# A change to a kernel

A Trainium2 kernel in Tile for eight cores. Each change is traced through the code before it is run; then its result is given, and at the end why.

## The inputs

From the reference program:

~~~python
kernel_name = 'mk_xattn_ffn_d2_seqx_r8_51dac0'
~~~

The reference program's inputs, by name, type and shape, before any split over the cores:

~~~text
x: bfloat16 [128, 64, 128]
ctx_1024: bfloat16 [128, 64, 128]
L0_xattn_Wq: bfloat16 [128, 128]
L0_xattn_bq: bfloat16 [128]
L0_xattn_Wk: bfloat16 [128, 128]
L0_xattn_bk: bfloat16 [128]
L0_xattn_Wv: bfloat16 [128, 128]
L0_xattn_bv: bfloat16 [128]
L0_xattn_Wo: bfloat16 [128, 128]
L0_xattn_bo: bfloat16 [128]
L0_xattn_Wg: bfloat16 [128, 1]
L0_xattn_ln_q_g: bfloat16 [128]
L0_xattn_ln_q_b: bfloat16 [128]
L0_xattn_ln_kv_g: bfloat16 [128]
L0_xattn_ln_kv_b: bfloat16 [128]
L0_xattn_ln_o_g: bfloat16 [128]
L0_xattn_ln_o_b: bfloat16 [128]
L0_ffn_w1_w: bfloat16 [512, 128]
L0_ffn_w1_s: bfloat16 [512]
L0_ffn_w2_w: bfloat16 [512, 128]
L0_ffn_w2_s: bfloat16 [512]
L0_ffn_h1_w: bfloat16 [512, 512]
L0_ffn_h1_s: bfloat16 [512]
L0_ffn_h2_w: bfloat16 [512, 512]
L0_ffn_h2_s: bfloat16 [512]
L0_ffn_w3_w: bfloat16 [128, 512]
L0_ffn_w3_s: bfloat16 [128]
L1_xattn_w_q: bfloat16 [128, 128]
L1_xattn_b_q: bfloat16 [128]
L1_xattn_w_k: bfloat16 [128, 128]
L1_xattn_b_k: bfloat16 [128]
L1_xattn_w_v: bfloat16 [128, 128]
L1_xattn_b_v: bfloat16 [128]
L1_xattn_w_o: bfloat16 [128, 128]
L1_xattn_b_o: bfloat16 [128]
L1_ffn_W1: bfloat16 [128, 512]
L1_ffn_b1: bfloat16 [512]
L1_ffn_W2: bfloat16 [512, 128]
L1_ffn_b2: bfloat16 [128]
~~~

## The kernel

This version passes the check below. Parts that the changes do not touch are left out, as marked.

~~~python
import concourse.bass as bass
import concourse.tile as tile
from concourse import mybir
from concourse.masks import make_identity
from concourse.libnrt import PhysicalAddress, get_dma_mask_from_physical
from concourse.replica_groups import logical_to_physical_core_id
BF = mybir.dt.bfloat16
F32 = mybir.dt.float32
I32 = mybir.dt.int32
AF = mybir.ActivationFunctionType
OP = mybir.AluOpType
AX = mybir.AxisListType
EPS = 1e-5
SCALE = 8.0 ** -0.5
def input_shard_spec():
    b = ("core_a", "core_b", "hbm")
    return {"x": (b, None, None), "ctx_1024": (b, None, None)}
class K:
    pass
class Plan:
    SAME = {"V": 0.128, "A": 0.2, "G": 0.1, "P": 0.0}
    CROSS = 0.21
    def __init__(self, slots):
        self.ops, self.ix, self.slots = [], {}, slots
    def op(self, name, eng, dur, deps, fn, table=None, alloc=None, free=None, ready=0.0, bias=0.0):
        assert name not in self.ix, name
        self.ix[name] = len(self.ops)
        self.ops.append(dict(name=name, eng=eng, dur=dur, deps=[self.ix[d] for d in deps], fn=fn, table=table, alloc=alloc,
                             free=[self.ix[f] for f in (free or [])], ready=ready, bias=bias))
    def lat(self, a, b):
        return self.SAME.get(a["eng"], 0.0) if a["eng"] == b["eng"] else self.CROSS
    def schedule(self):
        ops = self.ops
        n = len(ops)
        tail = [0.0] * n
        users = [[] for _ in range(n)]
        for i, o in enumerate(ops):
            for d in o["deps"]:
                users[d].append(i)
        for i in range(n - 1, -1, -1):
            tail[i] = ops[i]["dur"] + max([tail[u] + self.lat(ops[i], ops[u]) for u in users[i]], default=0.0)
        end = [None] * n
        start = [None] * n
        free_at = {}
        table = [None]
        slots = {t: [0.0] * c for t, c in self.slots.items()}
        waiting = [len(o["deps"]) for o in ops]
        ready = {i: ops[i]["ready"] for i in range(n) if not waiting[i]}
        pending = {}
        for i, o in enumerate(ops):
            for f in o["free"]:
                pending[f] = pending.get(f, 0) + 1
        last = {}
        order = []
        while ready:
# ... lines 56 to 70 left out
            for i, r in ready.items():
# ... lines 72 to 78 left out
                if o["table"] and table[0] and o["table"] != table[0] and ops[i0]["table"] in (None, table[0]):
                    continue
                if max(r, free_at.get(eng, 0.0)) <= t0 + 0.05 and tail[i] + o["bias"] > pk:
                    pick, pk = i, tail[i] + o["bias"]
            i = pick
            o = ops[i]
            r = ready.pop(i)
            if o["alloc"] is not None:
                s = slots[o["alloc"]]
                m = min(s)
                s.remove(m)
                r = max(r, m + self.CROSS)
            t = max(r, free_at.get(eng, 0.0))
            if o["table"]:
                if table[0] and o["table"] != table[0]:
# ... lines 94 to 96 left out
            free_at[eng] = end[i]
            order.append(i)
            for f in o["free"]:
                pending[f] -= 1
                last[f] = max(last.get(f, 0.0), end[i])
                if pending[f] == 0:
                    slots[ops[f]["alloc"]].append(last[f])
            for u in users[i]:
                waiting[u] -= 1
                if not waiting[u]:
                    ready[u] = max([ops[u]["ready"]] + [end[d] + self.lat(ops[d], ops[u]) for d in ops[u]["deps"]])
        assert len(order) == n, [o["name"] for i, o in enumerate(ops) if start[i] is None][:20]
        order.sort(key=lambda i: (start[i], i))
        self.start, self.end = start, end
        return order
    def issue(self):
        order = self.schedule()
        for i in order:
            self.ops[i]["fn"]()
def load(tc, ins, k):
    nc = tc.nc
    w = k.wp
    x, ctx = ins["x"], ins["ctx_1024"]
    k.ctx = k.act.tile([128, 8, 128], BF, name="ctx_sb")
    k.x = k.act.tile([128, 8, 128], BF, name="x_sb")
    xv = x.rearrange("(c q t) s d -> c q s t d", c=2, q=2)
    cv = ctx.rearrange("(p b) s d -> (b s) p d", b=2)
    def ld_x(c, eng):
        for q in range(2):
            eng.dma_start(out=k.x[64 * q:64 * q + 64, 4 * c:4 * c + 4], in_=xv[c, q])
    def ld_ctx(c, eng):
        eng.dma_start(out=k.ctx[:, 4 * c:4 * c + 4], in_=cv[:, 4 * c:4 * c + 4])
    def mat(name, key, eng):
        t = w.tile([128, 128], BF, name=name)
        eng.dma_start(out=t[:], in_=ins[key])
        return t
    k.ncol = 0
    k.cols_bf = w.tile([128, 64], BF, name="cols_bf")
    k.cols = w.tile([128, 64], F32, name="cols")
    k.colix = {}
    def col(eng, key, n=1):
        i = k.ncol
        k.ncol += n
        k.colix[key] = i
        src = ins[key]
        if len(src.shape) == 2:
            src = src.rearrange("p o -> (p o)")
        src = src.rearrange("(p c) -> p c", p=128)
        with nc.allow_non_contiguous_dma("small column"):
            eng.dma_start(out=k.cols_bf[:, i:i + n], in_=src)
# ... lines 147 to 149 left out
    k.Wkv0r = w.tile([128, 2, 128], BF, name="Wkv0r")
# ... lines 151 to 158 left out
    k.a1r = k.raw.tile([128, 4, 128], BF, name="a1r")
# ... lines 160 to 167 left out
    def big(name, key, shape, pat, eng, **kw):
        t = k.raw.tile(shape, BF, name=name)
        eng.dma_start(out=t[:], in_=ins[key].rearrange(pat, **kw))
        return t
    k.w1r = big("w1r", "L0_ffn_w1_w", [128, 4, 128], "(p c) i -> p c i", nc.sync, p=128)
    k.w2r = big("w2r", "L0_ffn_w2_w", [128, 4, 128], "(p c) i -> p c i", nc.sync, p=128)
    k.rows = w.tile([1, 3, 128], BF, name="rows")
    k.row4 = {}
    for i, key in enumerate(("L0_xattn_bo", "L1_xattn_b_o")):
        nc.sync.dma_start(out=k.rows[:, i, :], in_=ins[key].rearrange("(o d) -> o d", o=1))
    k.row4[2] = w.tile([1, 128], BF, name="row4_2")
    nc.sync.dma_start(out=k.row4[2][:], in_=ins["L1_ffn_b2"].rearrange("(o d) -> o d", o=1))
    k.go = w.tile([128, 128], BF, name="go")
    k.bo_ln = w.tile([128, 128], BF, name="bo_ln")
    for t, key in ((k.go, "L0_xattn_ln_o_g"), (k.bo_ln, "L0_xattn_ln_o_b")):
        nc.sync.dma_start(out=t[:], in_=ins[key].rearrange("(o d) -> o d", o=1).to_broadcast([128, 128]))
    k.h1r = big("h1r", "L0_ffn_h1_w", [128, 4, 512], "(p c) i -> p c i", nc.sync, p=128)
    k.h2r = big("h2r", "L0_ffn_h2_w", [128, 4, 512], "(p c) i -> p c i", nc.sync, p=128)
    k.w3r = big("w3r", "L0_ffn_w3_w", [128, 512], "o i -> o i", nc.sync)
    k.W1 = w.tile([128, 512], BF, name="W1")
    nc.sync.dma_start(out=k.W1[:], in_=ins["L1_ffn_W1"])
    k.W2 = w.tile([128, 4, 128], BF, name="W2")
    nc.sync.dma_start(out=k.W2[:], in_=ins["L1_ffn_W2"].rearrange("(p c) o -> p c o", p=128))
def consts(tc, k):
    nc = tc.nc
    w = k.wp
    k.ident = w.tile([128, 128], BF, name="ident")
    make_identity(nc, k.ident[:])
    k.cen = w.tile([128, 128], F32, name="cen")
    nc.gpsimd.tensor_scalar(out=k.cen[:], in0=k.ident[:], scalar1=1.0 / 128, scalar2=None, op0=OP.subtract)
    k.ones = w.tile([1, 128], BF, name="ones")
    nc.vector.memset(k.ones[:], 1.0)
    k.mask = w.tile([128, 4], F32, name="mask")
    nc.vector.tensor_reduce(
        out=k.mask[:], in_=k.ident[:].rearrange("p (g j d) -> p j g d", g=4, j=4),
        axis=AX.XY, op=OP.add)
def lazy(S, key, make):
    if key not in S:
        S[key] = make()
    return S[key]
def bc(ap, axis, shape):
    return ap.unsqueeze(axis).to_broadcast(shape)
def plan_prep(tc, k, P):
    nc = tc.nc
    w = k.wp
    flat = lambda t: t[:].rearrange("p a b -> p (a b)")
    k.Wkv0 = w.tile([128, 2, 128], BF, name="Wkv0")
    k.Wk0, k.Wv0 = k.Wkv0[:, 0, :], k.Wkv0[:, 1, :]
    k.Wq0 = w.tile([128, 128], BF, name="Wq0")
    k.Wg = w.tile([128, 1], BF, name="Wg")
    k.cT = k.act.tile([128, 1024], BF, name="cT")
    k.KT = [k.act.tile([128, 1024], BF, name=f"KT{i}") for i in range(2)]
    k.Vf = [k.act.tile([128, 8 * 16 * 2 * 9], BF, name=f"V{i}") for i in range(2)]
    k.V = [v[:].rearrange("p (a h b d) -> p a h b d", a=8, h=16, b=2) for v in k.Vf]
    k.rk = [k.act.tile([128, 4], F32, name=f"rk{c}") for c in range(2)]
    k.rv = [k.act.tile([128, 4], F32, name=f"rv{c}") for c in range(2)]
    S = {}
    def vset(i):
        def f():
            nc.gpsimd.memset(k.Vf[i][:].bitcast(F32), 0.0)
            for b in range(2):
                nc.gpsimd.memset(k.V[i][64 * b:64 * b + 64, :, :, b, 8:9], 1.0)
        return f
# ... lines 231 to 235 left out
    def wq():
        nc.vector.tensor_scalar(out=k.Wq0[:], in0=k.Wq0r[:], scalar1=k.col("L0_xattn_ln_q_g"), scalar2=None, op0=OP.mult)
        nc.vector.tensor_scalar(out=k.Wg[:], in0=k.colb("L0_xattn_Wg"), scalar1=k.col("L0_xattn_ln_q_g"), scalar2=None, op0=OP.mult)
    P.op("wq", "V", 0.3, ["cols0"], wq)
    k.gcen = w.tile([128, 128], BF, name="gcen")
    P.op("gcen", "V", 0.22, ["cols0"], lambda: nc.vector.tensor_scalar(
        out=k.gcen[:], in0=k.cen[:], scalar1=k.col("L0_xattn_ln_kv_g"), scalar2=None, op0=OP.mult))
    def kvw():
        S["kvw"] = k.ps.tile([128, 2, 128], F32, name="kvw", tag="mm")
        nc.tensor.matmul(flat(S["kvw"]), lhsT=k.gcen[:], rhs=flat(k.Wkv0r), start=True, stop=True)
    P.op("kvw", "P", 0.2, ["gcen"], kvw, alloc="mm", ready=6.0)
    P.op("kvwe", "A", 0.264, ["kvw"], lambda: nc.scalar.copy(k.Wkv0[:], S["kvw"][:]), free=["kvw"])
    k.wgb = w.tile([128, 128], BF, name="wgb")
    P.op("wgb", "G", 0.23, [], lambda: nc.gpsimd.tensor_copy(k.wgb[:], k.colb("L0_xattn_Wg").to_broadcast([128, 128])), ready=7.0)
    k.bq0 = w.tile([128, 1], F32, name="bq0")
    k.bv0 = w.tile([128, 1], BF, name="bv0")
    k.gc = w.tile([128, 1], F32, name="gc")
    def bias():
        ps = S["bias"] = k.ps.tile([128, 4], F32, name="bps", tag="mm")
        nc.tensor.matmul(ps[:, 0:1], lhsT=k.Wq0r[:], rhs=k.colb("L0_xattn_ln_q_b"), start=True, stop=True)
        nc.tensor.matmul(ps[:, 1:2], lhsT=k.Wkv0r[:, 1, :], rhs=k.colb("L0_xattn_ln_kv_b"), start=True, stop=True)
        nc.tensor.matmul(ps[:, 2:3], lhsT=k.wgb[:], rhs=k.colb("L0_xattn_ln_q_b"), start=True, stop=True)
    def bias_e():
        ps = S["bias"]
        nc.vector.tensor_tensor(out=k.bq0[:], in0=ps[:, 0:1], in1=k.col("L0_xattn_bq"), op=OP.add)
        nc.vector.tensor_tensor(out=k.bv0[:], in0=ps[:, 1:2], in1=k.col("L0_xattn_bv"), op=OP.add)
        nc.vector.tensor_scalar(out=k.gc[:], in0=ps[:, 2:3], scalar1=0.5, scalar2=None, op0=OP.mult)
    P.op("bias", "P", 0.3, ["wgb"], bias, alloc="mm", ready=8.0)
    P.op("biase", "V", 0.25, ["bias", "cols0"], bias_e, free=["bias"])
    for i in range(2):
        k.row4[i] = w.tile([1, 128], BF, name=f"row4_{i}")
    def row(i):
        def f():
            ps = S["row", i] = k.ps.tile([1, 128], F32, name="rowp", tag="mm")
            nc.tensor.matmul(ps[:], lhsT=(k.bv0[:], k.colb("L1_xattn_b_v"))[i], rhs=(k.Wo0[:], k.a1T[:, 3, :])[i], start=True, stop=False)
            nc.tensor.matmul(ps[:], lhsT=k.ones[:, 0:1], rhs=k.rows[:, i, :], start=False, stop=True)
        return f
    def row_e(i):
        return lambda: nc.vector.tensor_copy(k.row4[i][:], S["row", i][:])
    for c in range(2):
        stats(P, k, tc, f"c{c}", 4, lambda c=c: [k.ctx[:, 4 * c + t, :] for t in range(4)], [], ready=2.9 + 0.8 * c)
        chain(P, k, tc, f"c{c}", 4, [], out=lambda c=c: k.rk[c], mul=8.0, eps=8.0 * EPS)
        P.op(f"rv{c}", "V", 0.08, [f"ch_c{c}"], lambda c=c: nc.vector.tensor_scalar(
            out=k.rv[c][:], in0=k.rk[c][:], scalar1=8.0 ** 0.5, scalar2=None, op0=OP.mult))
        stats(P, k, tc, f"x{c}", 4, lambda c=c: [k.x[:, 4 * c + t, :] for t in range(4)], [], ready=3.0 + 2.5 * c)
        chain(P, k, tc, f"x{c}", 4, [], mul=1.0 + EPS, eps=EPS * EPS)
        def tr(c=c):
            ps = S["ct", c] = k.ps.tile([128, 4, 128], BF, name="ctp", tag="mm")
            for t in range(4):
                nc.tensor.transpose(ps[:, t, :], k.ctx[:, 4 * c + t, :], k.ident[:])
        P.op(f"ct{c}", "P", 0.45, [], tr, alloc="mm", ready=2.9 + 0.8 * c)
        P.op(f"cte{c}", "A", 0.478, [f"ct{c}"], lambda c=c: nc.scalar.copy(k.cT[:, c * 512:(c + 1) * 512], flat(S["ct", c])), free=[f"ct{c}"], ready=5.5)
    for i in range(2):
        for c in range(2):
# ... lines 290 to 294 left out
            def kt(n=n, src=src, Wk=Wk):
                ps = S["kt", n] = k.ps.tile([128, 512], F32, name="ktp", tag="mm")
                nc.tensor.matmul(ps[:], lhsT=Wk(), rhs=src, start=True, stop=True)
            def kte(n=n, i=i, c=c):
                nc.scalar.copy(k.KT[i][:, c * 512:(c + 1) * 512], S["kt", n][:])
            def vm(n=n, src=src, Wv=Wv):
                ps = S["v", n] = k.ps.tile([128, 4, 16, 8], F32, name="vp", tag="mm")
                for t in range(4):
                    nc.tensor.matmul(ps[:, t].rearrange("p a b -> p (a b)"), lhsT=src[:, t * 128:(t + 1) * 128], rhs=Wv(), start=True, stop=True)
            def ve(b, n=n, i=i, c=c):
                ps = S["v", n]
                out = k.V[i][64 * b:64 * b + 64, 4 * c:4 * c + 4, :, b, 0:8]
                if i == 0:
                    nc.vector.tensor_tensor(out=out, in0=ps[64 * b:64 * b + 64],
                                            in1=k.rv[c][64 * b:64 * b + 64].unsqueeze(2).unsqueeze(3).to_broadcast([64, 4, 16, 8]), op=OP.mult)
                else:
                    nc.scalar.copy(out, ps[64 * b:64 * b + 64])
# ... lines 312 to 322 left out
def plan_weights(tc, k, P, S):
# ... lines 324 to 326 left out
    k.a1T = w.tile([128, 4, 128], BF, name="a1T")
    k.w12T = w.tile([128, 2, 512], BF, name="w12T")
    k.h1T = w.tile([128, 4, 512], BF, name="h1T")
    k.h2T = w.tile([128, 4, 512], BF, name="h2T")
    k.w3T = w.tile([128, 4, 128], BF, name="w3T")
    def a1():
        ps = S["a1"] = k.ps.tile([128, 4, 128], BF, name="a1p", tag="mm")
        for j in range(4):
            nc.tensor.transpose(ps[:, j, :], k.a1r[:, j, :], k.ident[:])
# ... lines 336 to 338 left out
    for key, n in (("w1", 4), ("w2", 4), ("h1", 4), ("h2", 4), ("w3", 1)):
        for c in range(n):
            def dg(key=key, c=c):
                d = k.diag[key, c] = k.raw.tile([128, 128], BF, name=f"diag_{key}{c}")
                nc.gpsimd.tensor_scalar(out=d[:], in0=k.ident[:], scalar1=k.col(f"L0_ffn_{key}_s", c), scalar2=None, op0=OP.mult)
            P.op(f"dg_{key}{c}", "G", 0.574, ["cols1"], dg)
    def grp(name, tag, mms, out, deps, ready, dur):
        def f():
            ps = S[name] = (k.big if tag == "big" else k.ps).tile([128, len(mms) * 128], F32, name=name, tag=tag)
            for j, (l, r) in enumerate(mms):
                nc.tensor.matmul(ps[:, j * 128:(j + 1) * 128], lhsT=l, rhs=r(), start=True, stop=True)
        P.op(name, "P", dur, deps, f, alloc=tag, ready=ready)
        P.op(name + "e", "A", 0.05 + 0.107 * len(mms), [name], lambda: nc.scalar.copy(out, S[name][:]), free=[name])
    D = lambda key, c: (lambda: k.diag[key, c][:])
    for i, (r, key) in enumerate(((k.w1r, "w1"), (k.w2r, "w2"))):
        grp(key, "mm", [(r[:, c, :], D(key, c)) for c in range(4)], k.w12T[:, i, :], [f"dg_{key}{c}" for c in range(4)], 10.0, 0.45)
    for r, o, key in ((k.h1r, k.h1T, "h1"), (k.h2r, k.h2T, "h2")):
        for kc in range(0, 4, 2):
            mms = [(r[:, c].rearrange("p (i c) -> p c i", c=4)[:, kc + a], D(key, c)) for a in range(2) for c in range(4)]
            grp(f"{key}_{kc}", "big", mms, o[:, kc:kc + 2, :].rearrange("p a b -> p (a b)"), [f"dg_{key}{c}" for c in range(4)], 14.0, 0.8)
    grp("w3", "mm", [(k.w3r[:].rearrange("p (i c) -> p c i", c=4)[:, c], D("w3", 0)) for c in range(4)], flat(k.w3T), ["dg_w30"], 14.0, 0.45)
def stats(P, k, tc, tag, n, srcs, deps, ready=0.0, free=None):
    nc = tc.nc
    k.st[tag] = k.sm.tile([128, n, 6], F32, name="st_" + tag)
    k.mv[tag] = k.sm.tile([128, n, 2], F32, name="mv_" + tag)
    for t in range(n):
        P.op(f"bs_{tag}_{t}", "V", 0.2, deps, lambda t=t: nc.vector.bn_stats(out=k.st[tag][:, t, :], in_=srcs()[t]), ready=ready, free=free)
        P.op(f"ba_{tag}_{t}", "V", 0.075, [f"bs_{tag}_{t}"], lambda t=t: nc.vector.bn_aggr(out=k.mv[tag][:, t, :], in_=k.st[tag][:, t, :]))
def chain(P, k, tc, tag, n, deps, out=None, mul=1.0, eps=EPS, add=None):
    nc = tc.nc
    v = k.sm.tile([128, n], F32, name="v_" + tag)
    a = k.sm.tile([128, n], F32, name="a_" + tag)
    y = k.sm.tile([128, n], F32, name="y_" + tag)
    k.r[tag] = out() if out else k.sm.tile([128, n], F32, name="r_" + tag)
    mv = k.mv[tag]
    steps = []
    if add is None:
        steps.append(lambda: nc.vector.tensor_scalar(out=v[:], in0=mv[:, :, 1], scalar1=mul, scalar2=eps, op0=OP.mult, op1=OP.add))
    else:
        steps.append(lambda: nc.vector.tensor_tensor(out=v[:], in0=mv[:, :, 1], in1=add(), op=OP.add))
    steps.append(lambda: nc.vector.tensor_scalar(out=y[:].bitcast(I32), in0=v[:].bitcast(I32), scalar1=-0.5, scalar2=float(0x5F1FFFF9),
                                                 op0=OP.mult, op1=OP.add))
    for it, (c1, c2) in enumerate(((-0.703952253, 2.38924456 * 0.703952253), (-0.5, 1.5))):
        o = k.r[tag] if it else y
        steps.append(lambda: nc.vector.tensor_tensor(out=a[:], in0=y[:], in1=y[:], op=OP.mult))
        steps.append(lambda c1=c1: nc.vector.scalar_tensor_tensor(out=a[:], in0=a[:], scalar=c1, in1=v[:], op0=OP.mult, op1=OP.mult))
        steps.append(lambda c2=c2, o=o: nc.vector.scalar_tensor_tensor(out=o[:], in0=a[:], scalar=c2, in1=y[:], op0=OP.add, op1=OP.mult))
    prev = [f"ba_{tag}_{t}" for t in range(n)] + deps
    for i, st in enumerate(steps):
        nm = f"ch_{tag}" if i == len(steps) - 1 else f"ch{i}_{tag}"
        P.op(nm, "V", 0.073, prev, st)
        prev = [nm]
def norm_T(P, k, tc, q, tag, srcs, deps, stag=None, off=0):
    nc = tc.nc
    wk = k.wk[q]
    S = k.S
    stag = stag or tag
    for t in range(2):
        def nm(t=t):
            xn = lazy(S, ("xn", tag), lambda: wk.tile([128, 2, 128], BF, name="xn"))
            nc.vector.tensor_scalar(out=xn[:, t, :], in0=srcs()[t], scalar1=k.mv[stag][:, off + t, 0:1], scalar2=k.r[stag][:, off + t:off + t + 1],
                                    op0=OP.subtract, op1=OP.mult)
        P.op(f"nm_{tag}_{t}", "V", 0.223, [f"ch_{stag}"] + deps, nm)
    def tr():
        S["xt", tag] = k.ps.tile([128, 2, 128], BF, name="xtp", tag="mm")
        for t in range(2):
            nc.tensor.transpose(S["xt", tag][:, t, :], S["xn", tag][:, t, :], k.ident[:])
    P.op(f"tr_{tag}", "P", 0.25, [f"nm_{tag}_0", f"nm_{tag}_1"], tr, alloc="mm")
    def ev():
        k.xT[tag] = wk.tile([128, 256], BF, name="xT")
        nc.vector.tensor_copy(k.xT[tag][:], S["xt", tag][:].rearrange("p t c -> p (t c)"))
    P.op(f"xT_{tag}", "V", 0.198, [f"tr_{tag}"], ev, free=[f"tr_{tag}"])
def attention(P, k, tc, q, L, xtag, Wq, bq, wdeps):
    nc = tc.nc
    wk = k.wk[q]
    S = k.S
    n = f"_{L}{q}"
    c, ml = divmod(q, 2)
    def qm():
        S["q" + n] = k.ps.tile([128, 256], F32, name="qps", tag="mm")
        nc.tensor.matmul(S["q" + n][:], lhsT=Wq(), rhs=k.xT[xtag][:], start=True, stop=True)
    P.op("q" + n, "P", 0.2, [f"xT_{xtag}"] + wdeps, qm, alloc="mm")
    def qe():
        S["qb" + n] = wk.tile([128, 256], BF, name="qb")
        nc.scalar.activation(out=S["qb" + n][:], in_=S["q" + n][:], func=AF.Identity, bias=bq())
    P.op("qe" + n, "A", 0.357, ["q" + n], qe, free=["q" + n])
    for j in range(4):
        def mk(j=j):
            qx = lazy(S, "qx" + n, lambda: wk.tile([128, 4, 256], BF, name="qx"))
            (nc.vector if j < k.nqv else nc.gpsimd).tensor_scalar(out=qx[:, j, :], in0=S["qb" + n][:], scalar1=k.mask[:, j:j + 1], scalar2=None, op0=OP.mult)
        P.op(f"qx{n}_{j}", "V" if j < k.nqv else "G", 0.2 if j < k.nqv else 0.89, ["qe" + n], mk)
    for i in range(2):
        def sm(i=i):
            sp = S["s" + n, i] = k.big.tile([128, 2, 2, 256], F32, name="S", tag="big")
            for pp in range(2):
                p = 4 * c + 2 * pp + ml
                for b in range(2):
                    for j in range(2):
                        g = 2 * i + j
                        q0 = b * 128 + pp * 64
                        nc.tensor.matmul(sp[64 * b:64 * b + 64, j, pp],
                                         lhsT=k.KT[L][32 * g:32 * g + 32, p * 128 + b * 64:p * 128 + b * 64 + 64],
                                         rhs=S["qx" + n][32 * g:32 * g + 32, :, q0:q0 + 64], start=True, stop=True)
        def ex(pp, i=i):
            PT = lazy(S, "pt" + n, lambda: wk.tile([128, 4, 2, 4, 64], BF, name="PT"))
            sv = S["s" + n, i][:].rearrange("p j a (h q) -> p j a h q", h=4)
            if L:
                nc.scalar.activation(out=PT[:, 2 * i:2 * i + 2], in_=sv, func=AF.Exp, scale=SCALE)
            else:
                x = 2 * pp + ml
                nc.scalar.activation(out=PT[:, 2 * i:2 * i + 2, pp], in_=sv[:, :, pp], func=AF.Exp, scale=k.rk[c][:, x:x + 1])
        P.op(f"s{n}_{i}", "P", 0.43, [f"qx{n}_{j}" for j in range(4)] + [f"kte{L}{c}"], sm, alloc="big")
        if L:
            P.op(f"ex{n}_{i}", "A", 0.904, [f"s{n}_{i}"], lambda ex=ex: ex(None), table="exp", free=[f"s{n}_{i}"])
        else:
            P.op(f"ex{n}_{i}", "A", 0.571, [f"s{n}_{i}", f"ch_c{c}"], lambda ex=ex: ex(0), table="exp", free=[f"s{n}_{i}"])
            P.op(f"ex{n}_{i}b", "A", 0.571, [f"s{n}_{i}", f"ch_c{c}"], lambda ex=ex: ex(1), table="exp", free=[f"s{n}_{i}"])
    for i in range(2):
        def av(i=i):
            if i == 0:
                S["o" + n] = k.ps.tile([128, 16, 2, 9], F32, name="O", tag="mm")
            for h in range(8 * i, 8 * i + 8):
                for pp in range(2):
                    nc.tensor.matmul(S["o" + n][64 * pp:64 * pp + 64, h].rearrange("p a b -> p (a b)"), lhsT=S["pt" + n][:, h // 4, pp, h % 4, :],
                                     rhs=k.V[L][:, 4 * c + 2 * pp + ml, h].rearrange("p a b -> p (a b)"), start=True, stop=True)
        e = [f"ex{n}_{i}"] + ([] if L else [f"ex{n}_{i}b"])
        P.op(f"av{n}_{i}", "P", 0.45, e + ([f"av{n}_0"] if i else [f"ve{L}{c}0", f"ve{L}{c}1"]), av, alloc=None if i else "mm")
    def rc():
        S["rs" + n] = wk.tile([128, 16, 2], F32, name="rs")
        nc.vector.reciprocal(out=S["rs" + n][:], in_=S["o" + n][:, :, :, 8])
    P.op(f"rc{n}", "V", 0.265, [f"av{n}_1"], rc)
    def on():
        S["on" + n] = wk.tile([128, 2, 128], BF, name="On")
        nc.vector.tensor_tensor(out=S["on" + n][:].rearrange("p b (h d) -> p b h d", h=16),
                                in0=S["o" + n][:, :, :, 0:8].rearrange("p h b d -> p b h d"),
                                in1=S["rs" + n][:].rearrange("p h b -> p b h").unsqueeze(3).to_broadcast([128, 2, 16, 8]), op=OP.mult)
    P.op(f"on{n}", "V", 0.335, [f"rc{n}"], on, free=[f"av{n}_0"])
    def ot():
        S["ot" + n] = k.ps.tile([128, 2, 128], BF, name="otp", tag="mm")
        for t in range(2):
            nc.tensor.transpose(S["ot" + n][:, t, :], S["on" + n][:, t, :], k.ident[:])
    P.op(f"ot{n}", "P", 0.25, [f"on{n}"], ot, alloc="mm")
    def ote():
        S["oT" + n] = wk.tile([128, 2, 128], BF, name="OT")
        nc.vector.tensor_copy(S["oT" + n][:], S["ot" + n][:])
    P.op(f"ote{n}", "V", 0.198, [f"ot{n}"], ote, free=[f"ot{n}"])
def proj(P, k, tc, q, L, Wo, resid, rdeps):
    nc = tc.nc
    S = k.S
    n = f"_{L}{q}"
    def um():
        u = S["u" + n] = k.ps.tile([128, 2, 128], F32, name="U", tag="mm")
        nc.tensor.matmul(u[:], lhsT=k.ones[:], rhs=bc(k.row4[L][:], 1, [1, 2, 128]), start=True, stop=False)
        if resid:
            nc.tensor.matmul(u[:].rearrange("p t d -> p (t d)"), lhsT=k.ident[:], rhs=resid(), start=False, stop=False)
        for t in range(2):
            nc.tensor.matmul(u[:, t], lhsT=S[f"oT{n}"][:, t, :], rhs=Wo(), start=False, stop=t == 1)
    P.op(f"u{n}", "P", 0.7 if L else 0.5, [f"ote{n}", f"rowe{L}"] + rdeps, um, alloc="mm")
def plan_quad(tc, k, P, q):
    nc = tc.nc
    wk = k.wk[q]
    S = k.S
    c, ml = divmod(q, 2)
    flat = lambda t: t[:].rearrange("p a b -> p (a b)")
    norm_T(P, k, tc, q, f"x_{q}", lambda: [k.x[:, 2 * q + t, :] for t in range(2)], [], stag=f"x{c}", off=2 * ml)
    k.xb[q] = wk.tile([128, 2, 128], BF, name="xb")
    P.op(f"xb{q}", "G", 0.6, [], lambda: nc.gpsimd.tensor_tensor(out=k.xb[q][:], in0=k.x[:, 2 * q:2 * q + 2, :], in1=bc(k.bo_ln[:], 1, [128, 2, 128]), op=OP.add), ready=12.0)
    attention(P, k, tc, q, 0, f"x_{q}", lambda: k.Wq0[:], lambda: k.bq0[:], ["wq", "biase"])
    k.gate[q] = k.sm.tile([128, 2], F32, name=f"gate{q}")
    def gm():
        g = S["g", q] = k.ps.tile([128, 2], F32, name="gps", tag="mm")
        for t in range(2):
            nc.tensor.matmul(g[:, t:t + 1], lhsT=k.xT[f"x_{q}"][:, t * 128:(t + 1) * 128], rhs=k.Wg[:], start=True, stop=True)
    P.op(f"g{q}", "P", 0.1, [f"xT_x_{q}", "wq", "biase"], gm, alloc="mm", bias=-3.0)
    P.op(f"gt{q}", "A", 0.15, [f"g{q}"], lambda: nc.scalar.activation(out=k.gate[q][:], in_=S["g", q][:], func=AF.Tanh, scale=0.5, bias=k.gc[:]), table="exp", free=[f"g{q}"])
    def gv():
        g = k.gate[q]
        nc.gpsimd.tensor_scalar(out=g[:], in0=g[:], scalar1=0.5, scalar2=0.5, op0=OP.mult, op1=OP.add)
        nc.gpsimd.tensor_tensor(out=g[:], in0=g[:], in1=g[:], op=OP.mult)
        nc.gpsimd.tensor_scalar(out=g[:], in0=g[:], scalar1=1.0 / EPS, scalar2=1e-25, op0=OP.mult, op1=OP.max)
    P.op(f"gv{q}", "G", 0.7, [f"gt{q}"], gv)
    P.op(f"gr{q}", "V", 0.1, [f"gv{q}"], lambda: nc.vector.reciprocal(out=k.gate[q][:], in_=k.gate[q][:]))
    proj(P, k, tc, q, 0, lambda: k.Wo0[:], None, [])
    u = f"u_0{q}"
    k.ub[q] = wk.tile([128, 2, 128], BF, name="ub")
    stats(P, k, tc, f"o{q}", 2, lambda: [S[u][:, t] for t in range(2)], [u], free=[u])
    P.op(f"ub{q}", "A", 0.264, [u], lambda: nc.scalar.copy(k.ub[q][:], S[u][:]), free=[u])
    chain(P, k, tc, f"o{q}", 2, [f"gr{q}"], add=lambda: k.gate[q][:])
    k.x1[q] = wk.tile([128, 2, 128], BF, name="x1")
    for t in range(2):
        def nm(t=t):
            lazy(S, ("n1", q), lambda: wk.tile([128, 2, 128], BF, name="n1"))
            nc.vector.tensor_scalar(out=S["n1", q][:, t, :], in0=k.ub[q][:, t, :], scalar1=k.mv[f"o{q}"][:, t, 0:1], scalar2=k.r[f"o{q}"][:, t:t + 1],
                                    op0=OP.subtract, op1=OP.mult)
        P.op(f"nu{q}_{t}", "V", 0.223, [f"ch_o{q}", f"ub{q}"], nm)
    P.op(f"go{q}", "V", 0.22, [f"nu{q}_0", f"nu{q}_1"], lambda: nc.vector.tensor_tensor(
        out=S["n1", q][:], in0=S["n1", q][:], in1=bc(k.go[:], 1, [128, 2, 128]), op=OP.mult))
    P.op(f"x1{q}", "V", 0.22, [f"go{q}", f"xb{q}"], lambda: nc.vector.tensor_tensor(
        out=k.x1[q][:], in0=S["n1", q][:], in1=k.xb[q][:], op=OP.add))
    X1 = lambda: [k.x1[q][:, t, :] for t in range(2)]
    tf = f"f{q}"
    stats(P, k, tc, tf, 2, X1, [f"x1{q}"])
    chain(P, k, tc, tf, 2, [])
    norm_T(P, k, tc, q, tf, X1, [])
    for o in (0, 2):
        def ab(o=o):
            t = S["ab", q, o] = k.big.tile([128, 2, 2, 256], F32, name="ab", tag="big")
            for j in range(2):
                for a in range(2):
                    nc.tensor.matmul(t[:, j, a], lhsT=k.w12T[:, j, (o + a) * 128:(o + a + 1) * 128], rhs=k.xT[tf][:], start=True, stop=True)
        def si(o=o):
            S["sa", q, o] = wk.tile([128, 2, 256], BF, name="sa", bufs=2)
            nc.scalar.activation(out=S["sa", q, o][:], in_=S["ab", q, o][:, 0], func=AF.Silu)
        def hm(o=o):
            lazy(S, ("h", q), lambda: wk.tile([128, 4, 256], BF, name="h"))
            nc.vector.tensor_tensor(out=S["h", q][:, o:o + 2, :], in0=S["ab", q, o][:, 1], in1=S["sa", q, o][:], op=OP.mult)
        P.op(f"ab{q}_{o}", "P", 0.7, [f"xT_{tf}", "w1e", "w2e"], ab, alloc="big")
        P.op(f"si{q}_{o}", "A", 0.478, [f"ab{q}_{o}"], si, table="silu", free=[f"ab{q}_{o}"])
        P.op(f"hm{q}_{o}", "V", 0.602, [f"si{q}_{o}"], hm, free=[f"ab{q}_{o}"])
    prev = [f"hm{q}_0", f"hm{q}_2"]
    src = ("h", q)
    for l, W in ((1, lambda: k.h1T), (2, lambda: k.h2T)):
        def hmm(l=l, W=W, src=src):
            ps = S["gp", q, l] = k.big.tile([128, 4, 256], F32, name="gp", tag="big")
            for o in range(4):
                for kc in range(4):
                    nc.tensor.matmul(ps[:, o], lhsT=W()[:, kc, o * 128:(o + 1) * 128], rhs=S[src][:, kc, :], start=kc == 0, stop=kc == 3)
        def ge(l=l):
            S["gl", q, l] = wk.tile([128, 4, 256], BF, name="gl", bufs=2)
            nc.scalar.activation(out=S["gl", q, l][:], in_=S["gp", q, l][:], func=AF.Gelu)
        P.op(f"h{l}{q}", "P", 2.3, prev + [f"h{l}_0e", f"h{l}_2e"], hmm, alloc="big")
        P.op(f"ge{l}{q}", "A", 0.904, [f"h{l}{q}"], ge, table="gelu", free=[f"h{l}{q}"])
        prev = [f"ge{l}{q}"]
        src = ("gl", q, l)
    def y2():
        y = S["y2", q] = k.ps.tile([128, 2, 128], F32, name="y2", tag="mm")
        nc.tensor.matmul(flat(y), lhsT=k.ident[:], rhs=flat(k.x1[q]), start=True, stop=False)
        for t in range(2):
            for kc in range(4):
                nc.tensor.matmul(y[:, t], lhsT=S["gl", q, 2][:, kc, t * 128:(t + 1) * 128], rhs=k.w3T[:, kc, :], start=False, stop=(t == 1 and kc == 3))
    P.op(f"y2{q}", "P", 0.8, prev + ["w3e", f"x1{q}"], y2, alloc="mm")
    k.x2[q] = wk.tile([128, 2, 128], BF, name="x2")
# ... lines 581 to 591 left out
    k.x3[q] = wk.tile([128, 2, 128], BF, name="x3")
    P.op(f"x3{q}", "A", 0.264, [u1], lambda: nc.scalar.copy(k.x3[q][:], S[u1][:]), free=[u1])
    norm_T(P, k, tc, q, tt, lambda: [k.x3[q][:, t, :] for t in range(2)], [f"x3{q}"])
    for o in range(4):
        def rm(o=o):
            if o % 2 == 0:
                S["r", q, o // 2] = k.ps.tile([128, 2, 256], F32, name="rp", tag="mm")
            nc.tensor.matmul(S["r", q, o // 2][:, o % 2], lhsT=k.W1[:].rearrange("p (i c) -> p c i", c=4)[:, o], rhs=k.xT[tt][:], start=True, stop=True)
        P.op(f"rm{q}_{o}", "P", 0.2, [f"xT_{tt}"] + ([f"rm{q}_{o - 1}"] if o % 2 else []), rm, alloc=None if o % 2 else "mm")
    for o in range(4):
        def re(o=o):
            lazy(S, ("hr", q), lambda: wk.tile([128, 4, 256], BF, name="hr"))
            src = S["r", q, o // 2][:, o % 2]
            if o in k.rev:
                nc.vector.tensor_scalar(out=S["hr", q][:, o, :], in0=src, scalar1=k.col("L1_ffn_b1", o), scalar2=0.0, op0=OP.add, op1=OP.max)
            else:
                nc.scalar.activation(out=S["hr", q][:, o, :], in_=src, func=AF.Relu, bias=k.col("L1_ffn_b1", o))
        P.op(f"re{q}_{o}", "V" if o in k.rev else "A", 0.415 if o in k.rev else 0.357, [f"rm{q}_{o}", f"rm{q}_{o | 1}", "cols1"], re, free=[f"rm{q}_{o & 2}"])
    def y3(h):
        if h == 0:
            y = S["y3", q] = k.ps.tile([128, 2, 128], F32, name="y3", tag="mm")
            nc.tensor.matmul(flat(y), lhsT=k.ident[:], rhs=flat(k.x3[q]), start=True, stop=False)
            nc.tensor.matmul(y[:], lhsT=k.ones[:], rhs=bc(k.row4[2][:], 1, [1, 2, 128]), start=False, stop=False)
        y = S["y3", q]
        for kc in (2 * h, 2 * h + 1):
            for t in range(2):
                nc.tensor.matmul(y[:, t], lhsT=S["hr", q][:, kc, t * 128:(t + 1) * 128], rhs=k.W2[:, kc, :], start=False, stop=(t == 1 and kc == 3))
    for h in range(2):
        P.op(f"y3{q}_{h}", "P", 0.6 - 0.2 * h, [f"x3{q}"] + [f"re{q}_{o}" for o in (2 * h, 2 * h + 1)] + ([f"y3{q}_0"] if h else []), lambda h=h: y3(h), alloc=None if h else "mm")
    P.op(f"ye{q}", "A", 0.264, [f"y3{q}_1"], lambda: nc.scalar.copy(k.y[q], S["y3", q][:]), free=[f"y3{q}_0"])
def phys_of(arm, rank):
    return logical_to_physical_core_id(arm.logical - arm.logical % 8 + rank, arm.node_id_4)
def dma_mask(arm, rank):
    return get_dma_mask_from_physical(phys_of(arm, rank), phys_of(arm, 0))
def send(tc, k, cc, q, outs, sem):
    nc = tc.nc
    c, ml = divmod(q, 2)
    for arm in tc.SwitchCoreId([mybir.EngineType.Pool, mybir.EngineType.SP], n=128):
        rank = arm.logical % 8
        if rank == 0:
            ov = outs[0].rearrange("(r c q m t) s d -> r c m q s t d", r=8, c=2, q=2, m=2)
            for pp in range(2):
                nc.sync.dma_start(out=ov[0, c, ml, pp], in_=k.y[q][64 * pp:64 * pp + 64])
            if q == 0:
                cc.wait_entry_barrier(synchronizes=[k.land[:]])
            cc.wait_inc(sem, sum(dma_mask(arm, r).bit_count() for r in range(1, 8)), acquire=[k.land[:, q]])
            rv = outs[0].rearrange("(r c q m t) s d -> c m r q (t s d)", r=8, c=2, q=2, m=2)
            nc.sync.dma_start(out=rv[c, ml, 1:8], in_=k.land[1:8, q].rearrange("r q t s d -> r q (t s d)"))
        else:
            pa = PhysicalAddress.from_phys(phys_of(arm, 0), node_id=arm.node_id_4)
            cc.remote_dma(k.land[rank, q].rearrange("q t s d -> q s t d"), k.y[q].rearrange("p t d -> p (t d)"), remote_sem=sem,
                          pid=pa.pnc, routing_id=pa.rid, dma_engine_mask=dma_mask(arm, rank))
def kernel(tc, ins, outs):
# ... lines 645 to 648 left out
    k.land = nc.dram_tensor("land", [8, 4, 2, 2, 64, 128], BF)[:]
    E = mybir.EngineType
    with (
        tc.tile_pool(name="wp", bufs=1) as wp,
        tc.tile_pool(name="raw", bufs=1) as raw,
        tc.tile_pool(name="act", bufs=1) as act,
        tc.tile_pool(name="sm", bufs=1) as sm,
        tc.tile_pool(name="wk0", bufs=1) as wk0,
        tc.tile_pool(name="wk1", bufs=1) as wk1,
        tc.tile_pool(name="wk2", bufs=1) as wk2,
        tc.tile_pool(name="wk3", bufs=1) as wk3,
        tc.tile_pool(name="big", bufs=2, space=bass.MemoryType.PSUM) as big,
        tc.tile_pool(name="ps", bufs=4, space=bass.MemoryType.PSUM) as ps,
    ):
        k.wp, k.raw, k.act, k.sm, k.wk, k.big, k.ps = wp, raw, act, sm, (wk0, wk1, wk2, wk3), big, ps
        k.S, k.st, k.mv, k.r, k.xT, k.xb, k.gate, k.x1, k.x2, k.x3, k.ub = ({} for _ in range(11))
        k.nqv, k.rev = 4, ()
        k.y = [act.tile([128, 2, 128], BF, name=f"y{q}")[:] for q in range(4)]
        with tc.collective(replica_groups=[list(range(8))], shared_outs=[k.land], sems=4) as cc:
            with tc.manual_schedule(engines={E.PE, E.Activation, E.DVE, E.Pool, E.SP}):
                consts(tc, k)
                load(tc, ins, k)
                P = Plan({"big": 2, "mm": 4})
                plan_prep(tc, k, P)
                for q in range(4):
                    plan_quad(tc, k, P, q)
                P.issue()
            for q in range(4):
                send(tc, k, cc, q, outs, cc.sems[q])
~~~

## The check

Each version is built for the chip and then run in the instruction-level simulator with its race detector on. The run must end, and the outputs must be finite and agree with the reference within bounds. A version can fail by a data race, a semaphore race, a deadlock, NaN or inf, wrong values, a read of memory that it has not written, or a refusal by the build. The simulator fills memory that was never written with NaN and refuses most reads of bytes that still belong to an earlier tile. Tile gives a tile its slot at its first write; tiles of one tag take their slots in the order in which the code first writes them, while other ready work may be reordered; a deadlock over slots is found when the kernel is built. The race detector takes semaphore waits and drains, with what follows from them, as order. Queue order serves between TensorE's matmuls and transposes, except in the row-tile case below; on another engine it does not order a compute instruction's write after an earlier compute instruction's read, whatever the distance. It also counts as data races, when nothing orders them, two engines on one PSUM bank and 32-partition quadrant, reads included; two matmuls from different row tiles of one tiling mode into one bank and quadrant; and two Pool instructions in which different Q7 cores both read or both write the same 16 partitions, the cores being counted from each operand's start partition. A wait on an engine's compute instruction covers its earlier compute instructions. Most reads of SBUF or PSUM bytes last written under another tensor's name are refused, padding included.

## Change 1, to the kernel above

~~~diff
--- before.py
+++ after.py
@@ -11,6 +11,7 @@
 OP = mybir.AluOpType
 AX = mybir.AxisListType
 EPS = 1e-5
+SUM_LO, SUM_HI = 2.0 ** -80, 2.0 ** 80
 SCALE = 8.0 ** -0.5
 def input_shard_spec():
     b = ("core_a", "core_b", "hbm")
@@ -20,9 +21,11 @@
 class Plan:
     SAME = {"V": 0.128, "A": 0.2, "G": 0.1, "P": 0.0}
     CROSS = 0.21
-    def __init__(self, slots):
-        self.ops, self.ix, self.slots = [], {}, slots
+    def __init__(self, slots, exact=False):
+        self.ops, self.ix, self.slots, self.exact = [], {}, slots, exact
     def op(self, name, eng, dur, deps, fn, table=None, alloc=None, free=None, ready=0.0, bias=0.0):
+        if self.exact:
+            deps, free = [], None
         assert name not in self.ix, name
         self.ix[name] = len(self.ops)
         self.ops.append(dict(name=name, eng=eng, dur=dur, deps=[self.ix[d] for d in deps], fn=fn, table=table, alloc=alloc,
@@ -109,6 +112,9 @@
         order.sort(key=lambda i: (start[i], i))
         self.start, self.end = start, end
         return order
+    def run(self):
+        for o in self.ops:
+            o["fn"]()
     def issue(self):
         order = self.schedule()
         for i in order:
@@ -195,6 +201,8 @@
     make_identity(nc, k.ident[:])
     k.cen = w.tile([128, 128], F32, name="cen")
     nc.gpsimd.tensor_scalar(out=k.cen[:], in0=k.ident[:], scalar1=1.0 / 128, scalar2=None, op0=OP.subtract)
+    k.onec = w.tile([128, 1], BF, name="onec")
+    nc.vector.memset(k.onec[:], 1.0)
     k.ones = w.tile([1, 128], BF, name="ones")
     nc.vector.memset(k.ones[:], 1.0)
     k.mask = w.tile([128, 4], F32, name="mask")
@@ -376,13 +384,13 @@
         steps.append(lambda: nc.vector.tensor_scalar(out=v[:], in0=mv[:, :, 1], scalar1=mul, scalar2=eps, op0=OP.mult, op1=OP.add))
     else:
         steps.append(lambda: nc.vector.tensor_tensor(out=v[:], in0=mv[:, :, 1], in1=add(), op=OP.add))
-    steps.append(lambda: nc.vector.tensor_scalar(out=y[:].bitcast(I32), in0=v[:].bitcast(I32), scalar1=-0.5, scalar2=float(0x5F1FFFF9),
+    o = k.r[tag]
+    steps.append(lambda: nc.vector.tensor_scalar(out=y[:].bitcast(I32), in0=v[:].bitcast(I32), scalar1=-0.5, scalar2=float(0x5F375A00),
                                                  op0=OP.mult, op1=OP.add))
-    for it, (c1, c2) in enumerate(((-0.703952253, 2.38924456 * 0.703952253), (-0.5, 1.5))):
-        o = k.r[tag] if it else y
-        steps.append(lambda: nc.vector.tensor_tensor(out=a[:], in0=y[:], in1=y[:], op=OP.mult))
-        steps.append(lambda c1=c1: nc.vector.scalar_tensor_tensor(out=a[:], in0=a[:], scalar=c1, in1=v[:], op0=OP.mult, op1=OP.mult))
-        steps.append(lambda c2=c2, o=o: nc.vector.scalar_tensor_tensor(out=o[:], in0=a[:], scalar=c2, in1=y[:], op0=OP.add, op1=OP.mult))
+    steps.append(lambda: nc.vector.scalar_tensor_tensor(out=a[:], in0=y[:], scalar=0.612797553761289, in1=y[:], op0=OP.mult, op1=OP.mult))
+    steps.append(lambda: nc.vector.tensor_tensor(out=a[:], in0=a[:], in1=v[:], op=OP.mult))
+    steps.append(lambda: nc.vector.scalar_tensor_tensor(out=a[:], in0=a[:], scalar=-2.043313731993376, in1=a[:], op0=OP.add, op1=OP.mult))
+    steps.append(lambda: nc.vector.scalar_tensor_tensor(out=o[:], in0=a[:], scalar=1.8766170062854153, in1=y[:], op0=OP.add, op1=OP.mult))
     prev = [f"ba_{tag}_{t}" for t in range(n)] + deps
     for i, st in enumerate(steps):
         nm = f"ch_{tag}" if i == len(steps) - 1 else f"ch{i}_{tag}"
@@ -408,6 +416,56 @@
         k.xT[tag] = wk.tile([128, 256], BF, name="xT")
         nc.vector.tensor_copy(k.xT[tag][:], S["xt", tag][:].rearrange("p t c -> p (t c)"))
     P.op(f"xT_{tag}", "V", 0.198, [f"tr_{tag}"], ev, free=[f"tr_{tag}"])
+def exact_scores(k, tc, q, L):
+    nc = tc.nc
+    wk = k.wk[0]
+    S = k.S
+    n = f"_{L}{q}"
+    c, ml = divmod(q, 2)
+    qx = S["qx" + n]
+    PT = S["pt" + n] = k.wk[q].tile([128, 4, 2, 4, 64], BF, name="PT")
+    for pp in range(2):
+        p = 4 * c + 2 * pp + ml
+        if L:
+            KT = k.KT[1][:, p * 128:(p + 1) * 128]
+        else:
+            x = 2 * pp + ml
+            cn = wk.tile([128, 128], BF, name="xs_cn")
+            nc.vector.tensor_scalar(out=cn[:], in0=k.ctx[:, p, :], scalar1=k.rk[c][:, x:x + 1], scalar2=None, op0=OP.mult)
+            tp = k.ps.tile([128, 128], BF, name="xs_tp", tag="mm")
+            nc.tensor.transpose(tp[:], cn[:], k.ident[:])
+            cT = wk.tile([128, 128], BF, name="xs_cT")
+            nc.vector.tensor_copy(cT[:], tp[:])
+            kp = k.ps.tile([128, 128], F32, name="xs_kp", tag="mm")
+            nc.tensor.matmul(kp[:], lhsT=k.Wk0, rhs=cT[:], start=True, stop=True)
+            kt = wk.tile([128, 128], BF, name="xs_kt")
+            nc.vector.tensor_copy(kt[:], kp[:])
+            KT = kt[:]
+        for i in range(2):
+            s = k.big.tile([128, 2, 512], F32, name="xs_S", tag="big")
+            for j in range(2):
+                g = 2 * i + j
+                for h in range(4):
+                    for b in range(2):
+                        q0 = b * 128 + pp * 64
+                        nc.tensor.matmul(s[64 * b:64 * b + 64, j, h * 64:h * 64 + 64], lhsT=qx[32 * g:32 * g + 32, h, q0:q0 + 64],
+                                         rhs=KT[32 * g:32 * g + 32, b * 64:b * 64 + 64], start=True, stop=True)
+            sv = s[:, :, 0:256].rearrange("p j (h k) -> p j h k", h=4)
+            mx = wk.tile([128, 2, 4], F32, name="xs_mx")
+            nc.vector.tensor_reduce(out=mx[:], in_=sv, axis=AX.X, op=OP.max)
+            d = wk.tile([128, 2, 4, 64], F32, name="xs_D")
+            nc.vector.tensor_tensor(out=d[:], in0=sv, in1=mx[:].unsqueeze(3).to_broadcast([128, 2, 4, 64]), op=OP.subtract)
+            e = wk.tile([128, 2, 4, 64], BF, name="xs_E")
+            nc.scalar.activation(out=e[:], in_=d[:], func=AF.Exp, scale=SCALE if L else 1.0)
+            t = k.big.tile([128, 2, 2, 512], BF, name="xs_T", tag="big")
+            for j in range(2):
+                for h in range(4):
+                    for b in range(2):
+                        nc.tensor.transpose(t[64 * b:64 * b + 64, b, j, h * 64:h * 64 + 64], e[64 * b:64 * b + 64, j, h, :],
+                                            k.ident[64 * b:64 * b + 64, 64 * b:64 * b + 64])
+            for b in range(2):
+                nc.vector.tensor_copy(PT[64 * b:64 * b + 64, 2 * i:2 * i + 2, pp],
+                                      t[64 * b:64 * b + 64, b, :, 0:256].rearrange("p j (h k) -> p j h k", h=4))
 def attention(P, k, tc, q, L, xtag, Wq, bq, wdeps):
     nc = tc.nc
     wk = k.wk[q]
@@ -427,7 +485,9 @@
             qx = lazy(S, "qx" + n, lambda: wk.tile([128, 4, 256], BF, name="qx"))
             (nc.vector if j < k.nqv else nc.gpsimd).tensor_scalar(out=qx[:, j, :], in0=S["qb" + n][:], scalar1=k.mask[:, j:j + 1], scalar2=None, op0=OP.mult)
         P.op(f"qx{n}_{j}", "V" if j < k.nqv else "G", 0.2 if j < k.nqv else 0.89, ["qe" + n], mk)
-    for i in range(2):
+    if P.exact:
+        P.op(f"pt{n}", "V", 0.0, [], lambda: exact_scores(k, tc, q, L))
+    for i in range(0 if P.exact else 2):
         def sm(i=i):
             sp = S["s" + n, i] = k.big.tile([128, 2, 2, 256], F32, name="S", tag="big")
             for pp in range(2):
@@ -461,17 +521,17 @@
                 for pp in range(2):
                     nc.tensor.matmul(S["o" + n][64 * pp:64 * pp + 64, h].rearrange("p a b -> p (a b)"), lhsT=S["pt" + n][:, h // 4, pp, h % 4, :],
                                      rhs=k.V[L][:, 4 * c + 2 * pp + ml, h].rearrange("p a b -> p (a b)"), start=True, stop=True)
-        e = [f"ex{n}_{i}"] + ([] if L else [f"ex{n}_{i}b"])
+        e = [f"pt{n}"] if P.exact else [f"ex{n}_{i}"] + ([] if L else [f"ex{n}_{i}b"])
         P.op(f"av{n}_{i}", "P", 0.45, e + ([f"av{n}_0"] if i else [f"ve{L}{c}0", f"ve{L}{c}1"]), av, alloc=None if i else "mm")
     def rc():
-        S["rs" + n] = wk.tile([128, 16, 2], F32, name="rs")
-        nc.vector.reciprocal(out=S["rs" + n][:], in_=S["o" + n][:, :, :, 8])
+        S["rs" + n] = k.rs[q][:, L]
+        nc.vector.reciprocal(out=k.rs[q][:, L], in_=S["o" + n][:, :, :, 8])
     P.op(f"rc{n}", "V", 0.265, [f"av{n}_1"], rc)
     def on():
         S["on" + n] = wk.tile([128, 2, 128], BF, name="On")
         nc.vector.tensor_tensor(out=S["on" + n][:].rearrange("p b (h d) -> p b h d", h=16),
                                 in0=S["o" + n][:, :, :, 0:8].rearrange("p h b d -> p b h d"),
-                                in1=S["rs" + n][:].rearrange("p h b -> p b h").unsqueeze(3).to_broadcast([128, 2, 16, 8]), op=OP.mult)
+                                in1=S["rs" + n].rearrange("p h b -> p b h").unsqueeze(3).to_broadcast([128, 2, 16, 8]), op=OP.mult)
     P.op(f"on{n}", "V", 0.335, [f"rc{n}"], on, free=[f"av{n}_0"])
     def ot():
         S["ot" + n] = k.ps.tile([128, 2, 128], BF, name="otp", tag="mm")
@@ -619,6 +679,32 @@
     for h in range(2):
         P.op(f"y3{q}_{h}", "P", 0.6 - 0.2 * h, [f"x3{q}"] + [f"re{q}_{o}" for o in (2 * h, 2 * h + 1)] + ([f"y3{q}_0"] if h else []), lambda h=h: y3(h), alloc=None if h else "mm")
     P.op(f"ye{q}", "A", 0.264, [f"y3{q}_1"], lambda: nc.scalar.copy(k.y[q], S["y3", q][:]), free=[f"y3{q}_0"])
+def check_sums(P, k, tc, q):
+    nc = tc.nc
+    S = k.S
+    k.flag[q] = k.act.tile([1, 1], I32, name=f"flag{q}")
+    rs = k.rs[q][:].rearrange("p l h b -> p (l h b)")
+    def cl():
+        S["cl", q] = k.sm.tile([128, 64], F32, name=f"cl{q}")
+        nc.gpsimd.tensor_scalar(out=S["cl", q][:], in0=rs, scalar1=SUM_HI, scalar2=SUM_LO, op0=OP.min, op1=OP.max)
+    def ne():
+        S["ne", q] = k.sm.tile([128, 64], BF, name=f"ne{q}")
+        nc.gpsimd.tensor_tensor(out=S["ne", q][:], in0=S["cl", q][:], in1=rs, op=OP.not_equal)
+    def cnt():
+        S["cnt", q] = k.ps.tile([1, 64], F32, name="cnt", tag="mm")
+        nc.tensor.matmul(S["cnt", q][:], lhsT=k.onec[:], rhs=S["ne", q][:], start=True, stop=True)
+    P.op(f"cl{q}", "G", 0.25, [f"rc_1{q}", f"rc_0{q}"], cl)
+    P.op(f"ne{q}", "G", 0.2, [f"cl{q}"], ne)
+    P.op(f"cnt{q}", "P", 0.1, [f"ne{q}"], cnt, alloc="mm")
+    P.op(f"fl{q}", "V", 0.15, [f"cnt{q}"], lambda: nc.vector.tensor_reduce(out=k.flag[q][:], in_=S["cnt", q][:], axis=AX.X, op=OP.max), free=[f"cnt{q}"])
+def again(tc, k, q):
+    nc = tc.nc
+    v = nc.values_load(k.flag[q][:], min_val=0, max_val=128)
+    with tc.If(v > 0):
+        k.S = {}
+        P = Plan({}, exact=True)
+        plan_quad(tc, k, P, q)
+        P.run()
 def phys_of(arm, rank):
     return logical_to_physical_core_id(arm.logical - arm.logical % 8 + rank, arm.node_id_4)
 def dma_mask(arm, rank):
@@ -663,6 +749,8 @@
         k.wp, k.raw, k.act, k.sm, k.wk, k.big, k.ps = wp, raw, act, sm, (wk0, wk1, wk2, wk3), big, ps
         k.S, k.st, k.mv, k.r, k.xT, k.xb, k.gate, k.x1, k.x2, k.x3, k.ub = ({} for _ in range(11))
         k.nqv, k.rev = 4, ()
+        k.flag = {}
+        k.rs = [act.tile([128, 2, 16, 2], F32, name=f"rs{q}") for q in range(4)]
         k.y = [act.tile([128, 2, 128], BF, name=f"y{q}")[:] for q in range(4)]
         with tc.collective(replica_groups=[list(range(8))], shared_outs=[k.land], sems=4) as cc:
             with tc.manual_schedule(engines={E.PE, E.Activation, E.DVE, E.Pool, E.SP}):
@@ -672,6 +760,8 @@
                 plan_prep(tc, k, P)
                 for q in range(4):
                     plan_quad(tc, k, P, q)
+                    check_sums(P, k, tc, q)
                 P.issue()
             for q in range(4):
+                again(tc, k, q)
                 send(tc, k, cc, q, outs, cc.sems[q])
~~~

### Trace

1. Hunks in order.
 - Constants `SUM_LO, SUM_HI` = 2^-80, 2^80.
 - `Plan` gains `exact`, which clears `deps` and `free`; `run` calls every `fn` in insertion order.
 - `consts` adds `k.onec` [128,1] BF.
 - `chain` replaces two iterations (six steps) with one cubic step (four), still on `v`, `a`, `y`, `k.r[tag]`.
 - `exact_scores` is new: six `xs_` SBUF tags in `wk0`, PSUM tags "mm" and "big", and `PT` in `wk[q]`.
 - `attention` calls it if `P.exact`; `rs` moves from `wk` to `k.rs[q]` in `act`.
 - `check_sums` adds `cl`, `ne`, `cnt`, `flag`; `again` adds `values_load` and `tc.If`.
 - `kernel` wires these in.

2. `chain`: is the new estimate accurate? With z = y²v, step one gives a = 0.6128y², step two 0.6128z, step three `(a - 2.04331) * a`, step four `(a + 1.87662) * y`. At z = 1: 0.6128·(0.6128 − 2.0433) = −0.8766, and 1.8766 − 0.8766 = 1.0000. Expanded, this is 1.8766 − 1.2521z + 0.3755z², close to the third-order 15/8 − 10/8·z + 3/8·z². A seed off by 3.4% moves z by 0.068, leaving about (5/16)·0.068³, near 1e-4, which is below a bf16 rounding step.
 The seed constant 0x5F375A00 is a multiple of 512, so fp32 holds it; the fp32 add rounds the bit pattern to a multiple of 64 or 128, a relative 1e-5. For the gate tags v reaches about 1e25; y is then 3e-13 and y² 1e-25, still normal. `o = k.r[tag]` is bound once per call, so no late binding. Values hold.

3. `chain` dependencies: the steps are linked through `prev`, and `a` is both input and output at the same positions. The Trainium skill's Vector engine page warns that its drain does not make a same-engine read-after-write safe; here every step touches tracked tiles, so the semaphores come from their access histories. The last step keeps the name `ch_{tag}`, so consumers still resolve.

4. `rs`: who writes all 64 columns before `cl` reads them? `k.rs[q]` is [128,2,16,2]; `rc` writes `k.rs[q][:, L]` for L = 0 and 1, 32 columns each, over 128 partitions. `cl` depends on `rc_1{q}` and `rc_0{q}`. `S["rs"+n]` is now an AP and the `[:]` was dropped at its read. Every byte is written under the name `rs{q}`.

5. `check_sums` operands. `cl` and `ne` on Pool read SBUF only. `cnt` contracts `onec` [128,1] with `ne` [128,64] into [1,64] fp32 PSUM; both operands are BF at partition 0. `fl` on the Vector engine reads PSUM and writes I32 SBUF, a max and not a sum. Could two Pool cores clash between `cl` and `ne`? All operands start at partition 0, so each core keeps its own 16 partitions. `cnt` has `alloc="mm"` and its only reader frees it, so the slot model counts it. For a sum in range, min then max return `rs` unchanged, `ne` is 0, and the flag is 0. An infinite sum gives rs 0, clamped to 2^-80, and is flagged.

6. `again`: does anything after the branch depend on it being taken? `send` reads `k.y[q]`, allocated once in `kernel`; `ye` in the main plan writes it, and the redo overwrites the same tile. The next quads read `k.x`, `k.ctx`, `k.rk`, `k.V`, `k.KT`, `k.mv["x{c}"]`, `k.r["x{c}"]`, each under a tag that the redo does not allocate. So neither path leaves an unwritten read. The send for q comes after its redo in program order, and its DMA reads the tracked tile `y{q}`.

7. Redo slots. `k.S = {}` precedes `plan_quad`, so every `lazy` key makes a new tile. In insertion order does a `bufs=1` tag get reused while its earlier tile is needed? `xT` for `x_{q}` is read by `qm` and `gm`, both before `norm_T` for `f{q}`. `PT` of L = 0 is read by `av` before L = 1 writes. `sa` has two buffers, for o = 0 and 2. "mm": `rm` opens two tiles, then `re` drains them, then `y3` opens one; at most three appear live. Lines 581 to 591 are partly left out and are not guessed at. No cycle shows in the printed part.

8. `exact_scores` matmuls: two row tiles in one bank? `s` is [128,2,512] fp32, 4096 bytes, j choosing a 2 KiB bank. The row tile is `32 * g` with g = 2i+j, so bank j sees only g for that i; i = 0 uses g 0,1 and i = 1 uses g 2,3 in a newly obtained tile. b = 0 and 1 share the row tile and write partitions 0–63 and 64–127. Columns h·64 reach 256, inside the bank. Each group is one matmul with `start=True`, so clearing has-written bits loses nothing.

9. Transposes: `t` is [128,2,2,512] BF, 4096 bytes; index b strides 2·512·2 = 2048 bytes, a whole bank. Row tile 64b writes bank b only, at partitions 64b, so the two row tiles are in different banks. Runs of 64 bf16 start at multiples of 128 bytes, so pairs fill aligned words as the Trainium skill's PSUM page requires of 2-byte transposes. With two "big" slots: first `s` takes A, `t` B, the next `s` A after `d` and `mx` have read it, and those waited on the matmuls.

10. Indexing: `s` rows are queries, columns keys; after the transpose, partitions 64b.. are keys and columns (h, query), matching `PT[64b.., 2i+j, pp, h, q]`. `q0 = b * 128 + pp * 64` and the key block b·64 match the old `sm`. For L = 0 `ctx[:, p]` is scaled per token by `rk[c][:, x]`, x = 2·pp+ml, and projected by `Wk0`; the exponent then needs scale 1.0. Subtracting a row maximum cancels in the normalisation. `d` has one PSUM input and one SBUF input, legal. All of `mx`, `d`, `e` is written before its read.

11. Weighing: no fault follows from the printed lines. SBUF growth is about 4 KiB in `wk0` plus under 3 KiB elsewhere, small. The riskiest new access is the row-tiled transposes into `t`, closed by `t[64 * b:64 * b + 64, b, j, ...]`, which gives each row tile its own bank. The remaining doubt is the branch with tiles allocated inside it at build. The forecast is a pass.

Verdict before the run: it passes the check (chance of passing: 77 in 100).

### Result

The version was refused by the build.

~~~text
AssertionError: tensor_tensor on nc.gpsimd: not_equal with in0 dt.float32, in1 dt.float32 and out dt.bfloat16 has no Pool-engine datapath: with a floating-point out the Pool engine runs only pow, or add, subtract and mult on floating-point inputs (neuron-cc: NCC_IBIR766 "the Pool engine only supports pow/add/subtract/mult for float TensorTensor", or NCC_IXCG966 / NCC_IXCG083 when in0 is a 32- or 64-bit integer); use nc.vector.tensor_tensor
~~~

## Trying a fix

The message refuses a `tensor_tensor` on `nc.gpsimd` with op `not_equal`, both inputs fp32 and a bfloat16 output. Only the line in `ne()` of `check_sums` fits: `in0` is `cl{q}`, F32, `in1` is the flattened `k.rs[q]`, F32, and `out` is `ne{q}`, BF. With a floating-point output a Pool `tensor_tensor` has only pow, and add, subtract and mult on floating-point inputs, so a comparison has no datapath there. Step 5 checked memories and cores, not this. A repair has to keep a nonnegative 0/1 mark, since `cnt` adds marks over partitions and `fl` takes a max; a Pool subtract would give signed marks that can cancel or be missed. The comparison therefore goes to the Vector engine, and its plan entry with it. The other printed Pool `tensor_tensor` calls are add and mult.

~~~diff
--- before.py
+++ after.py
@@ -690,10 +690,10 @@
     def ne():
         S["ne", q] = k.sm.tile([128, 64], BF, name=f"ne{q}")
-        nc.gpsimd.tensor_tensor(out=S["ne", q][:], in0=S["cl", q][:], in1=rs, op=OP.not_equal)
+        nc.vector.tensor_tensor(out=S["ne", q][:], in0=S["cl", q][:], in1=rs, op=OP.not_equal)
     def cnt():
         S["cnt", q] = k.ps.tile([1, 64], F32, name="cnt", tag="mm")
         nc.tensor.matmul(S["cnt", q][:], lhsT=k.onec[:], rhs=S["ne", q][:], start=True, stop=True)
     P.op(f"cl{q}", "G", 0.25, [f"rc_1{q}", f"rc_0{q}"], cl)
-    P.op(f"ne{q}", "G", 0.2, [f"cl{q}"], ne)
+    P.op(f"ne{q}", "V", 0.2, [f"cl{q}"], ne)
     P.op(f"cnt{q}", "P", 0.1, [f"ne{q}"], cnt, alloc="mm")
     P.op(f"fl{q}", "V", 0.15, [f"cnt{q}"], lambda: nc.vector.tensor_reduce(out=k.flag[q][:], in_=S["cnt", q][:], axis=AX.X, op=OP.max), free=[f"cnt{q}"])
~~~

The refused form is gone: the Vector engine compares, with both SBUF inputs starting at partition 0, and Tile orders it after the Pool clamp and before the matmul. No tile or byte is added. The clamp stays a Pool `tensor_scalar`, whose min has no printed precedent, though `gv` uses max there. The build stopped early, so a fault in `values_load`, the branch or `exact_scores` may still be hidden; that is the main weight against a pass. Chance of passing: 69 in 100.

The patched version passed the check.

The run confirms that the comparison on the Vector engine builds, and that `min` in a Pool `tensor_scalar` is accepted; the patched version was not run on a chip. The patch cures the fault and adds no wait beyond those that the data need, though the comparison now takes its place in the Vector engine's queue. It gives up only Pool as the place of this comparison. The pass does not show whether any flag was above 0, so the values of `exact_scores` are not proven by it.

## Why change 1 failed

The deciding rule comes from the message: with a floating-point output, a Pool `tensor_tensor` runs only pow, or add, subtract and mult on floating-point inputs. The builder asserts while it traces `ne`, before any slot or wait matters. Before the change the printed Pool `tensor_tensor` calls, in `xb` and `gv`, kept to `OP.add` and `OP.mult`, which protected them.

On a chip. The build refuses this version, so no program exists and nothing reaches a chip.

The trace in hindsight. Step 5 passed over the fault. It had the line in hand and wrote "`cl` and `ne` on Pool read SBUF only", then tested partitions, cores and the slot count. The operation with its dtypes was never set against the engine.

The printed code held the sign: the kernel before the change has no comparison in its printed Pool `tensor_tensor` calls, so `not_equal` was a new use among them. That shows where to look, but the refusal itself rests on a rule of the builder, which had to be known.

Step 11 placed the remaining doubt on the branch and its tiles, and the riskiest access on the transposes into `t`; neither bears on this refusal, and the patched version passes with both unchanged. The numbers recounted in steps 2, 8 and 9 hold: 1.0000 at z = 1, 4096 bytes for `s` and for `t`, 2048 bytes per step of b.

To carry over. When a change adds a Pool `tensor_tensor`, check its ALU operation together with its input and output dtypes: with a floating-point output the build accepts only pow, or add, subtract and mult on floating-point inputs, so a comparison such as `not_equal` is refused, though its operands are in SBUF and correctly shaped.
